# A change to a kernel

A Trainium2 kernel in raw Bass. Each change is traced through the code before it is run; then its result is given, and at the end why.

## The inputs

The reference program's inputs, by name, type and shape:

~~~text
L0_attn_hidden_states: float32 [2, 2048, 128]
L0_attn_rel_pos: float32 [1]
L0_attn_Wq: float32 [128, 128]
L0_attn_Wk: float32 [128, 128]
L0_attn_Wv: float32 [128, 128]
L0_attn_Wo: float32 [128, 128]
L0_ffn_Wg: float32 [128, 8]
L0_ffn_W1: float32 [8, 128, 256]
L0_ffn_W2: float32 [8, 256, 128]
~~~

## The kernel

This version passes the check below. Parts that the changes do not touch are left out, as marked.

~~~python
from contextlib import ExitStack
import concourse.bass as bass
from concourse import mybir
F32 = mybir.dt.float32
F32R = mybir.dt.float32r
U32 = mybir.dt.uint32
ALU = mybir.AluOpType
ACT = mybir.ActivationFunctionType
AX_X = mybir.AxisListType.X
P = 128
HEADS = 8
DH = P // HEADS
CHUNK = 64
PAIRS = HEADS // 2
PW = 2 * DH
TILE = 512
GROUPS = TILE // P
CHUNKS = TILE // CHUNK
EXPERTS = 8
HIDDEN = 256
HALVES = HIDDEN // P
LN_EPS = 1e-5
TOP_EPS = 1e-8
BIG = 3.4028234e38
PARTS = 4
DMA = 16
C_IDENT = 0
C_DECAY = C_IDENT + P
C_DQ = C_DECAY + HEADS * CHUNK
C_DK = C_DQ + CHUNK
C_EVEN = C_DK + P
C_ODD = C_EVEN + 1
C_DS = C_ODD + 1
C_SMASK = C_DS + 1
C_LOW = C_SMASK + PW
C_HIGH = C_LOW + 8
C_IOTA = C_HIGH + 8
C_MHALF = C_IOTA + EXPERTS
C_HALF = C_MHALF + GROUPS
C_ALL = C_HALF + GROUPS * 2
class Tile:
    def __init__(self, pair, k, first):
        self.pair, self.k, self.first = pair, k, first
        self.index = pair * 2 + k
        self.parity = k % 2
        self.exists = first >= 0
    def back(self, n):
        return Tile(self.pair, self.k - n, self.first - n)
    def count(self, per_tile, n=None):
        return self.pair * (2 * per_tile) + (self.k * per_tile + (per_tile if n is None else n))
    def count2(self, per_tile):
        return self.pair * per_tile + (self.k // 2 + 1) * per_tile
def tile(n):
    return Tile(n // 2, n % 2, n)
NONE = Tile(0, -9, -9)
def build(nc, x, wq, wk, wv, wo, wg, w1, w2, constants, scratch, out):
# ... lines 57 to 62 left out
    with ExitStack() as ctx:
        def sb(name, shape, dt=F32):
            return ctx.enter_context(nc.sbuf_tensor(name, shape, dt))
        def sem(name):
            return ctx.enter_context(nc.semaphore(name))
        cst = sb("cst", [P, C_ALL])
        w_attn = sb("w_attn", [P, 4, P])
# ... lines 70 to 79 left out
        rstd = sb("rstd", [P, 2, GROUPS])
        xn1 = sb("xn1", [P, GROUPS, P])
        xn1_t = sb("xn1_t", [P, TILE])
        q_m = sb("q_m", [P, 2, TILE])
        q_d = sb("q_d", [P, TILE])
        k_t = sb("k_t", [P, TILE])
        k_d = sb("k_d", [P, GROUPS, P])
        v_z = sb("v_z", [P, GROUPS * PAIRS, 4, DH])
        attn = sb("attn", [P, PAIRS, GROUPS, 2, CHUNK])
        state = sb("state", [P, CHUNKS + 1, PW])
        state_m = sb("state_m", [P, CHUNKS, PW])
        o_t = sb("o_t", [P, GROUPS, 2, CHUNK])
        x2 = sb("x2", [P, 2, GROUPS, P])
        xn2 = sb("xn2", [P, GROUPS, P])
        x_hi = sb("x_hi", [P, 2, TILE], F32R)
        x_lo = sb("x_lo", [P, 2, TILE], F32R)
        top = sb("top", [P, GROUPS])
        logits = sb("logits", [P, GROUPS, EXPERTS])
# ... lines 98 to 110 left out
        scale = sb("scale", [P, 2, EXPERTS, TILE])
# ... lines 112 to 114 left out
        act_f = sb("act_f", [P, 2, HALVES, TILE])
        act_hi = sb("act_hi", [P, 4, HALVES, TILE], F32R)
        act_lo = sb("act_lo", [P, 4, HALVES, TILE], F32R)
        y_t = sb("y_t", [P, GROUPS, P])
        out_sb = sb("out_sb", [P, GROUPS, P])
        h_ps = ctx.enter_context(nc.psum_tensor("h_ps", [P, 2, HALVES, TILE], F32))
        y_ps = ctx.enter_context(nc.psum_tensor("y_ps", [P, TILE], F32))
        bank = [ctx.enter_context(nc.psum_tensor(f"bank{i}", [P, TILE], F32)) for i in range(3)]
        score_bank = (bank[0], bank[1], bank[2], bank[0])
        chunk_bank = (bank[1], bank[2])
        first_loaded = sem("first_loaded")
        w1_loaded, w2_loaded, wg_loaded = sem("w1_loaded"), sem("w2_loaded"), sem("wg_loaded")
        hi_split, lo_split = sem("hi_split"), sem("lo_split")
        zeroed = sem("zeroed")
        x_loaded = [sem(f"x_loaded{i}") for i in range(2)]
        norm_step = [sem(f"norm_step{i}") for i in range(2)]
        variance_ready = [sem(f"variance_ready{i}") for i in range(2)]
        rstd_ready = [sem(f"rstd_ready{i}") for i in range(2)]
        xn1_ready = sem("xn1_ready")
        t1_done = sem("t1_done")
        xn1_t_ready = sem("xn1_t_ready")
        q_done, k_done, v_done, kt_done = sem("q_done"), sem("k_done"), sem("v_done"), sem("kt_done")
        q_m_ready = sem("q_m_ready")
        q_d_ready = sem("q_d_ready")
        k_t_ready = sem("k_t_ready")
        k_d_ready = sem("k_d_ready")
        v_z_ready = sem("v_z_ready")
        qk_done = sem("qk_done")
        attn_ready = sem("attn_ready")
        u_done = sem("u_done")
        state_step = sem("state_step")
        state_ready = sem("state_ready")
        av_done = sem("av_done")
        o_t_ready = sem("o_t_ready")
        wo_done = sem("wo_done")
        x2_ready = sem("x2_ready")
# ... lines 151 to 160 left out
        combine_ready = sem("combine_ready")
        root_ready = sem("root_ready")
        root_t_done = sem("root_t_done")
        root_t_ready = sem("root_t_ready")
# ... lines 165 to 179 left out
        ROUTER_STEPS = 9
        ident = cst[:, C_IDENT:C_IDENT + P]
        def wait_apart(eng, semaphore, value):
            eng.wait_ge(semaphore, value)
            eng.sem_inc(passed[eng.engine], 1)
        def chunk_of(ap, c):
            return ap[..., CHUNK * c:CHUNK * (c + 1)]
        def ring(t, e, n):
            return (EXPERTS * t.parity + e) % n
        def steps(eng, run):
            run(NONE, tile(0))
            run(tile(0), tile(1))
            if LOOP:
                with eng.Fori(0, (tiles - 2) // 2) as pair:
                    run(Tile(pair, 1, 1), Tile(pair, 2, 2))
                    run(Tile(pair, 2, 2), Tile(pair, 3, 3))
            else:
                for n in range(1, tiles - 1):
                    run(tile(n), tile(n + 1))
            run(tile(tiles - 1), NONE)
            run(tile(tiles), NONE)
        block = ctx.enter_context(nc.Block())
        @block.sync
        def _(sp):
            sp.dma_start(x_in[:, 0], x_t[0]).then_inc(x_loaded[0], DMA)
            sp.dma_start(cst[:], constants).then_inc(first_loaded, DMA)
            for n, w in enumerate((wq, wk, wv, wo)):
                sp.dma_start(w_attn[:, n], w).then_inc(first_loaded, DMA)
            sp.dma_start(x_in[:, 1], x_t[1]).then_inc(x_loaded[1], DMA)
            sp.sem_inc(out_free, DMA)
            def scales(t):
                wait_apart(sp, root_t_ready, t.count(1))
                if t.back(2).exists:
                    for j in range(PARTS):
                        sp.wait_ge(scale_loaded[t.parity][j], t.back(2).count2(DMA))
                sp.dma_start(scratch[t.parity].rearrange("(r p) -> r p", p=P), combine_t[:]).then_inc(root_stored, DMA)
                wait_apart(sp, root_stored, t.count(DMA))
                if t.back(2).exists:
                    sp.wait_ge(act_s_ready, t.back(2).count(EXPERTS))
                for j in range(PARTS):
                    part = slice(j * row // PARTS, (j + 1) * row // PARTS)
                    sp.dma_start(scale[:, t.parity].rearrange("p e n -> p (e n)")[:, part],
                                 scratch[t.parity, part].partition_broadcast(P)).then_inc(scale_loaded[t.parity][j], DMA)
            def load(t):
                wait_apart(sp, x2_ready, t.back(2).count(1))
                sp.dma_start(x_in[:, t.parity], x_t[bass.ds(t.index, 1)].rearrange("a p g d -> p (a g) d")
                             ).then_inc(x_loaded[t.parity], DMA)
            def store(t):
                wait_apart(sp, out_ready, t.count(1))
                sp.dma_start(out_t[bass.ds(t.index, 1)].rearrange("a p g d -> p (a g) d"), out_sb[:]
                             ).then_inc(out_free, DMA)
            def both(t):
                scales(t)
                load(Tile(t.pair, t.k + 2, t.first + 2))
                if t.back(1).exists:
                    store(t.back(1))
            both(tile(0))
            both(tile(1))
            if LOOP:
                with sp.Fori(1, tiles // 2 - 1) as pair:
                    both(Tile(pair, 0, 2))
                    both(Tile(pair, 1, 3))
            else:
                for n in range(2, tiles - 2):
                    both(tile(n))
            for n in range(tiles - 2, tiles):
                scales(tile(n))
                store(tile(n - 1))
            store(tile(tiles - 1))
            sp.wait_ge(out_free, DMA * (tiles + 1))
        @block.tensor
        def _(pe):
            def keep_warm(n):
                for _ in range(n):
                    pe.matmul(h_ps[:, 0, 0, 0:256], zeros[:, 0:P], zeros[:], start=True, stop=True)
# ... lines 255 to 294 left out
            def project_qk(a):
                pe.wait_ge(xn1_t_ready, a.count(1))
                if a.back(1).exists:
                    pe.wait_ge(x_lo_ready, a.back(1).count(1))
                pe.matmul(bank[1][:], w_attn[:, 0], xn1_t[:], start=True, stop=True).then_inc(q_done, 1)
                if a.back(1).exists:
                    pe.wait_ge(logits_ready, a.back(1).count(1))
                pe.matmul(bank[2][:], w_attn[:, 1], xn1_t[:], start=True, stop=True).then_inc(k_done, 1)
            def project_v(a):
                for g in range(GROUPS):
                    last = pe.matmul(bank[0][:, P * g:P * (g + 1)], xn1_t[:, P * g:P * (g + 1)], w_attn[:, 2],
                                     start=True, stop=True)
                last.then_inc(v_done, 1)
            def transpose_k(a):
                pe.wait_ge(q_d_ready, a.count(1))
                pe.wait_ge(k_t_ready, a.count(1))
                for g in range(GROUPS):
                    last = pe.transpose(bank[1][:, P * g:P * (g + 1)], k_t[:, P * g:P * (g + 1)], ident)
                last.then_inc(kt_done, 1)
            def scores(a, pair, f):
                if pair == 0:
                    pe.wait_ge(v_z_ready, a.count(1))
                if pair == 1:
                    pe.wait_ge(k_d_ready, a.count(1))
                if pair == 2 and f.exists:
                    pe.wait_ge(root_t_ready, f.count(1))
                if pair == 3:
                    pe.wait_ge(attn_ready, a.count(PAIRS, 1))
                b = score_bank[pair]
                rows = slice(PW * pair, PW * (pair + 1))
                for g in range(GROUPS):
                    for c in range(2):
                        last = pe.matmul(b[CHUNK * c:CHUNK * (c + 1), P * g:P * (g + 1)],
                                         chunk_of(k_t[rows], 2 * g + c), chunk_of(q_m[rows], 2 * g + c),
                                         start=(g == 0), stop=(g == GROUPS - 1), skip_group_check=True)
                last.then_inc(qk_done, 1)
            def state_updates(a):
                wait_apart(pe, attn_ready, a.count(PAIRS, 3))
                for g in range(GROUPS):
                    for pair in range(PAIRS):
                        for c in range(2):
                            rows = slice(CHUNK * c, CHUNK * (c + 1))
                            cols = slice(PW * pair, PW * (pair + 1))
                            last = pe.matmul(chunk_bank[c][cols, PW * g:PW * (g + 1)], k_d[rows, g, cols],
                                             v_z[rows, PAIRS * g + pair, ::3], start=(g == 0),
                                             stop=(g == GROUPS - 1), skip_group_check=True)
                last.then_inc(u_done, 1)
            def outputs(a, groups):
                if 0 in groups:
                    pe.wait_ge(attn_ready, a.count(PAIRS))
                    wait_apart(pe, state_ready, a.count(1))
                for g in groups:
                    for j in range(2):
                        for pair in range(PAIRS):
                            for c in range(2):
                                rows = slice(CHUNK * c, CHUNK * (c + 1))
                                pe.matmul(chunk_bank[c][PW * pair:PW * (pair + 1), CHUNK * g:CHUNK * (g + 1)],
                                          v_z[rows, PAIRS * g + pair, 2 * j:2 * j + 2], attn[rows, pair, g, j],
                                          start=(g == 0 and j == 0), stop=False, skip_group_check=True)
                for g in groups:
                    for c in range(2):
                        for pair in range(PAIRS):
                            rows = slice(PW * pair, PW * (pair + 1))
                            last = pe.matmul(chunk_bank[c][rows, CHUNK * g:CHUNK * (g + 1)], state_m[rows, 2 * g + c],
                                             chunk_of(q_d[rows], 2 * g + c), start=False,
                                             stop=(g == GROUPS - 1), skip_group_check=True)
                if GROUPS - 1 in groups:
                    last.then_inc(av_done, 1)
            def project_out(a, p):
                if p.exists:
                    pe.wait_ge(out_ready, p.count(1))
                pe.wait_ge(o_t_ready, a.count(1))
                for g in range(GROUPS):
                    last = pe.matmul(bank[0][:, P * g:P * (g + 1)], o_t[:, g], w_attn[:, 3], start=True, stop=True)
                last.then_inc(wo_done, 1)
            def transpose_xn2(a):
                pe.wait_ge(xn2_ready, a.count(1))
                for g in range(GROUPS):
                    last = pe.transpose(bank[1][:, P * g:P * (g + 1)], xn2[:, g], ident)
                last.then_inc(t2_done, 1)
            def route(a):
                if a.first == 0:
                    pe.wait_ge(hi_split, 2)
                    pe.wait_ge(lo_split, 2)
                pe.wait_ge(x_hi_ready, a.count(1))
                pe.wait_ge(x_lo_ready, a.count(1))
                for g in range(GROUPS):
                    o = bank[2][:, EXPERTS * g:EXPERTS * (g + 1)]
                    hi, lo = (part[:, a.parity, P * g:P * (g + 1)] for part in (x_hi, x_lo))
                    pe.matmul(o, lo, wg_hi[:], start=True, stop=False)
                    pe.matmul(o, hi, wg_lo[:], start=False, stop=False)
                    last = pe.matmul(o, hi, wg_hi[:], start=False, stop=True)
                last.then_inc(router_done, 1)
            def transpose_roots(f):
                pe.wait_ge(combine_ready, f.count(1))
                pe.transpose(bank[2][0:EXPERTS * GROUPS, 0:P], combine_r[:].rearrange("p e g -> p (e g)"), ident
                             ).then_inc(root_t_done, 1)
            def transpose_y(p, a):
                if not p.exists:
                    return
                if a.exists:
                    pe.wait_ge(attn_ready, a.count(PAIRS))
                elif p.first == tiles - 2:
                    pe.wait_ge(x2_ready, tiles)
                else:
                    pe.wait_ge(out_ready, p.back(1).count(1))
                pe.wait_ge(y_t_ready, p.count(1))
                for g in range(GROUPS):
                    last = pe.transpose(bank[0][:, P * g:P * (g + 1)], y_t[:, g], ident)
                last.then_inc(yt_done, 1)
            def run(f, a):
                p = f.back(1)
                on = f.exists and f.first < tiles
                def expert(do, n):
                    if n >= 0 and on:
                        do(f, n)
                    if n < 0 and p.exists:
                        do(p, EXPERTS + n)
                def w2_slot(n):
                    if n % EXPERTS:
                        expert(w2_low, n - 1)
                    expert(w2_high, n)
                def warm(n):
                    if not f.exists:
                        keep_warm(n)
# ... lines 420 to 429 left out
                    project_v(a)
                w2_slot(-3)
                if a.exists:
                    transpose_k(a)
                expert(w1_product, 0)
                if on:
                    transpose_roots(f)
                if a.exists:
                    scores(a, 0, f)
                    scores(a, 1, f)
# ... lines 440 to 450 left out
                transpose_y(p, a)
                w2_slot(0)
                if a.exists:
                    outputs(a, (0, 1))
                expert(w1_product, 3)
                if a.exists:
                    outputs(a, (2, 3))
                warm(WARM[2])
                w2_slot(1)
                if a.exists:
# ... lines 461 to 468 left out
                warm(WARM[4])
            pe.wait_ge(zeroed, 1)
            keep_warm(WARM[5])
            pe.wait_ge(first_loaded, 5 * DMA)
            steps(pe, run)
        @block.vector
        def _(dve):
# ... lines 476 to 492 left out
            def statistics_x(a):
                dve.wait_ge(x_loaded[a.parity], a.count2(DMA))
                norm_statistics(a, 0, x_in[:, a.parity])
            def normalise_x(a):
                if a.back(1).exists:
                    dve.wait_ge(t1_done, a.back(1).count(1))
                normalise(a, 0, x_in[:, a.parity], xn1, xn1_ready)
            def scale_h(t, e):
                if e % (EXPERTS // PARTS) == 0:
                    dve.wait_ge(scale_loaded[t.parity][e // (EXPERTS // PARTS)], t.count2(DMA))
                dve.wait_ge(h_done, t.count(EXPERTS, e + 1))
                if EXPERTS * t.first + e >= 2:
                    dve.wait_ge(act_f_ready, t.count(EXPERTS, e - 1))
                nc.vector.scalar_tensor_tensor(
                    out=act_s[:, ring(t, e, 2)], in0=h_ps[:, ring(t, e, 2)], scalar=0.0,
                    in1=scale[:, t.parity, e].unsqueeze(1).to_broadcast([P, HALVES, TILE]),
                    op0=ALU.max, op1=ALU.mult).then_inc(act_s_ready, 1)
            def decay_q(a):
                dve.wait_ge(q_m_ready, a.count(1))
                if a.back(1).exists:
                    dve.wait_ge(av_done, a.back(1).count(1))
                nc.vector.tensor_tensor(
                    q_d[:].rearrange("p (c i) -> p c i", i=CHUNK), bank[1][:].rearrange("p (c i) -> p c i", i=CHUNK),
                    cst[:, C_DQ:C_DQ + CHUNK].unsqueeze(1).to_broadcast([P, CHUNKS, CHUNK]), ALU.mult
                ).then_inc(q_d_ready, 1)
            def low(t, e):
                dve.wait_ge(act_f_ready, t.count(EXPERTS, e + 1))
                if EXPERTS * t.first + e >= 4:
                    dve.wait_ge(y_done, t.count(EXPERTS, e - 3))
                nc.vector.tensor_tensor(act_lo[:, ring(t, e, 4), 1], act_f[:, ring(t, e, 2), 1],
                                        act_hi[:, ring(t, e, 4), 1].bitcast(F32), ALU.subtract
                                        ).then_inc(act_lo2_ready, 1)
            def copy_v(a):
                dve.wait_ge(v_done, a.count(1))
                nc.vector.tensor_copy(v_z[:, :, ::3], bank[0][:].rearrange("p (n h d) -> p n h d", h=2, d=DH)
                                      ).then_inc(v_z_ready, 1)
            def decay_k(a):
                dve.wait_ge(kt_done, a.count(1))
                nc.vector.tensor_tensor(
                    k_d[:], bank[1][:].rearrange("p (g d) -> p g d", d=P),
                    cst[:, C_DK:C_DK + P].unsqueeze(1).to_broadcast([P, GROUPS, P]), ALU.mult
                ).then_inc(k_d_ready, 1)
            def decay_scores(a, pair):
                dve.wait_ge(qk_done, a.count(PAIRS, pair + 1))
                table = cst[:, C_DECAY + P * pair:C_DECAY + P * (pair + 1)]
                nc.vector.tensor_tensor(
                    attn[:, pair].rearrange("p g j i -> p g (j i)"),
                    score_bank[pair][:].rearrange("p (g n) -> p g n", n=P),
                    table.unsqueeze(1).to_broadcast([P, GROUPS, P]), ALU.mult).then_inc(attn_ready, 1)
            def scan_states(a):
                if a.back(1).exists:
                    dve.wait_ge(state_step, a.back(1).count(CHUNKS + 1))
                else:
                    dve.wait_ge(zeroed, 3)
                nc.vector.tensor_scalar(state[:, 0], state[:, CHUNKS], cst[:, bass.ds(a.index + C_LOW, 1)],
                                        cst[:, bass.ds(a.index + C_HIGH, 1)], ALU.max, ALU.min
                                        ).then_inc(state_step, 1)
                dve.wait_ge(u_done, a.count(1))
                for c in range(CHUNKS):
                    dve.wait_ge(state_step, a.count(CHUNKS + 1, c + 1))
                    nc.vector.scalar_tensor_tensor(
                        out=state[:, c + 1], in0=state[:, c], scalar=cst[:, C_DS:C_DS + 1],
                        in1=chunk_bank[c % 2][:, PW * (c // 2):PW * (c // 2 + 1)], op0=ALU.mult, op1=ALU.add
                    ).then_inc(state_step, 1)
                dve.wait_ge(state_step, a.count(CHUNKS + 1))
                nc.vector.tensor_tensor(
                    state_m[:], state[:, 0:CHUNKS],
                    cst[:, C_SMASK:C_SMASK + PW].unsqueeze(1).to_broadcast([P, CHUNKS, PW]), ALU.mult
                ).then_inc(state_ready, 1)
            def add_attention(a):
                dve.wait_ge(wo_done, a.count(1))
                nc.vector.tensor_tensor(x2[:, a.parity], bank[0][:].rearrange("p (g d) -> p g d", d=P),
                                        x_in[:, a.parity], ALU.add).then_inc(x2_ready, 1)
                dve.wait_ge(x2_ready, a.count(1))
            def low_x(a):
                dve.wait_ge(x_hi_ready, a.count(1))
                nc.vector.tensor_tensor(x_lo[:, a.parity], bank[1][:], x_hi[:, a.parity].bitcast(F32), ALU.subtract
                                        ).then_inc(x_lo_ready, 1)
# ... lines 571 to 577 left out
            def by_expert(ap):
                return ap.unsqueeze(2).to_broadcast([P, GROUPS, EXPERTS])
            def choose(a):
                done = [0]
                def step(ins):
                    ins.then_inc(router_step, 1)
                    done[0] += 1
                def after(n):
                    dve.wait_ge(router_step, a.count(ROUTER_STEPS, n))
# ... lines 587 to 609 left out
                nc.vector.tensor_tensor(share[:], best[:, :, 0:2], r_denom[:].unsqueeze(2).to_broadcast([P, GROUPS, 2]),
                                        ALU.mult).then_inc(share_ready, 1)
                assert done[0] == ROUTER_STEPS - 1
            def spread_roots(a):
# ... lines 614 to 621 left out
                nc.vector.tensor_tensor(combine_r[:].rearrange("p e g -> p g e"), spread[:, 0], spread[:, 1],
                                        ALU.add).then_inc(combine_ready, 1)
            def add_experts(p):
                dve.wait_ge(yt_done, p.count(1))
                dve.wait_ge(out_free, p.count(DMA))
                nc.vector.tensor_tensor(out_sb[:], bank[0][:].rearrange("p (g d) -> p g d", d=P), x2[:, p.parity],
                                        ALU.add).then_inc(out_ready, 1)
            def run(f, a):
                p = f.back(1)
                on = f.exists and f.first < tiles
                def expert(do, n):
                    if n >= 0 and on:
                        do(f, n)
                    if n < 0 and p.exists:
                        do(p, EXPERTS + n)
# ... lines 637 to 687 left out
                expert(low, 3)
            nc.vector.memset(zeros[:], 0.0).then_inc(zeroed, 1)
            nc.vector.memset(v_z[:], 0.0).then_inc(zeroed, 1)
            nc.vector.memset(state[:, CHUNKS], 0.0).then_inc(zeroed, 1)
            dve.wait_ge(first_loaded, 5 * DMA)
            dve.wait_ge(zeroed, 3)
            steps(dve, run)
        @block.scalar
        def _(act):
            act.wait_ge(zeroed, 1)
            nc.scalar.activation(table_load[:], zeros[:, 0:1], ACT.Exp)
            act.wait_ge(first_loaded, 5 * DMA)
            act.dma_start(wg_in[:], wg).then_inc(wg_loaded, DMA)
            act.dma_start(w1_in[:], w1.rearrange("e d h -> d e h")).then_inc(w1_loaded, DMA)
            act.dma_start(w2_in[:], w2.rearrange("e (n h) d -> h (e n) d", h=P)).then_inc(w2_loaded, DMA)
            def square(t, e):
                act.wait_ge(act_s_ready, t.count(EXPERTS, e + 1))
                if EXPERTS * t.first + e >= 4:
                    act.wait_ge(y_done, t.count(EXPERTS, e - 3))
                nc.scalar.activation(act_hi[:, ring(t, e, 4)], act_s[:, ring(t, e, 2)], ACT.Square
                                     ).then_inc(act_hi_ready, 1)
                if EXPERTS * t.first + e >= 2:
                    act.wait_ge(act_lo1_ready, t.count(EXPERTS, e - 1))
                    act.wait_ge(act_lo2_ready, t.count(EXPERTS, e - 1))
                nc.scalar.activation(act_f[:, ring(t, e, 2)], act_s[:, ring(t, e, 2)], ACT.Square
                                     ).then_inc(act_f_ready, 1)
            def copy_xn1(a):
                act.wait_ge(t1_done, a.count(1))
                if a.back(1).exists:
                    act.wait_ge(v_done, a.back(1).count(1))
                nc.scalar.copy(xn1_t[:], bank[0][:]).then_inc(xn1_t_ready, 1)
            def mask_q(a):
                act.wait_ge(q_done, a.count(1))
                nc.scalar.activation(q_m[:, 0], bank[1][:], ACT.Copy, scale=cst[:, C_EVEN:C_EVEN + 1])
                nc.scalar.activation(q_m[:, 1], bank[1][:], ACT.Copy, scale=cst[:, C_ODD:C_ODD + 1]
                                     ).then_inc(q_m_ready, 1)
            def copy_k(a):
                act.wait_ge(k_done, a.count(1))
                nc.scalar.copy(k_t[:], bank[2][:]).then_inc(k_t_ready, 1)
            def copy_y(p):
                act.wait_ge(y_done, p.count(EXPERTS))
                if p.back(1).exists:
                    act.wait_ge(yt_done, p.back(1).count(1))
                nc.scalar.copy(y_t[:].rearrange("p g n -> p (g n)"), y_ps[:]).then_inc(y_t_ready, 1)
            def copy_o(a):
                act.wait_ge(av_done, a.count(1))
                for c in range(2):
                    last = nc.scalar.copy(o_t[:, :, c], chunk_bank[c][:, 0:TILE // 2].rearrange("p (g i) -> p g i", i=CHUNK))
                last.then_inc(o_t_ready, 1)
            def high_x(a):
                act.wait_ge(t2_done, a.count(1))
                if a.back(2).exists:
                    act.wait_ge(h_done, a.back(2).count(EXPERTS))
                nc.scalar.copy(x_hi[:, a.parity], bank[1][:]).then_inc(x_hi_ready, 1)
            def exponentiate(a):
                act.wait_ge(logits_ready, a.count(1))
                nc.scalar.activation(expd[:], logits[:], ACT.Exp).then_inc(expd_ready, 1)
            def high_weights(loaded, hi, whole):
                act.wait_ge(loaded, DMA)
                nc.scalar.copy(hi[:], whole[:]).then_inc(hi_split, 1)
            def copy_roots(a):
                act.wait_ge(root_t_done, a.count(1))
                if a.back(1).exists:
                    act.wait_ge(root_stored, a.back(1).count(DMA))
                nc.scalar.copy(combine_t[:], bank[2][0:EXPERTS * GROUPS, 0:P]).then_inc(root_t_ready, 1)
            def run(f, a):
                p = f.back(1)
                on = f.exists and f.first < tiles
                def expert(do, n):
                    if n >= 0 and on:
                        do(f, n)
                    if n < 0 and p.exists:
                        do(p, EXPERTS + n)
# ... lines 761 to 763 left out
                if on:
                    exponentiate(f)
                if a.exists:
                    mask_q(a)
                    copy_k(a)
                expert(square, -2)
                if on:
                    copy_roots(f)
                if a.exists and a.first == 0:
                    high_weights(w1_loaded, w1_hi, w1_in)
                    high_weights(wg_loaded, wg_hi, wg_in)
# ... lines 775 to 786 left out
                expert(square, 4)
            act.wait_ge(first_loaded, 5 * DMA)
            steps(act, run)
        @block.gpsimd
        def _(pool):
            def low(t, e):
                pool.wait_ge(act_f_ready, t.count(EXPERTS, e + 1))
                if EXPERTS * t.first + e >= 4:
                    pool.wait_ge(y_done, t.count(EXPERTS, e - 3))
                nc.gpsimd.tensor_tensor(act_lo[:, ring(t, e, 4), 0], act_f[:, ring(t, e, 2), 0],
                                        act_hi[:, ring(t, e, 4), 0].bitcast(F32), ALU.subtract
                                        ).then_inc(act_lo1_ready, 1)
            def root_variance(t, which):
                pool.wait_ge(variance_ready[which], t.count(1))
                nc.gpsimd.tensor_tensor(rstd[:, which], variance[:, which], cst[:, C_MHALF:C_MHALF + GROUPS], ALU.pow
                                        ).then_inc(rstd_ready[which], 1)
            def root_shares(t):
                pool.wait_ge(share_ready, t.count(1))
                nc.gpsimd.tensor_tensor(root[:].rearrange("p g n -> p (g n)"), share[:].rearrange("p g n -> p (g n)"),
                                        cst[:, C_HALF:C_HALF + GROUPS * 2], ALU.pow).then_inc(root_ready, 1)
            def split(hi, lo, whole, n):
                pool.wait_ge(hi_split, n)
                nc.gpsimd.tensor_tensor(lo[:], whole[:], hi[:].bitcast(F32), ALU.subtract).then_inc(lo_split, 1)
            def run(f, a):
                p = f.back(1)
                on = f.exists and f.first < tiles
                def expert(do, n):
                    if n >= 0 and on:
                        do(f, n)
                    if n < 0 and p.exists:
                        do(p, EXPERTS + n)
                if a.exists and a.first != 1:
                    root_variance(a, 0)
                expert(low, -4)
                expert(low, -3)
                if on:
                    root_shares(f)
                if a.exists and a.first == 0:
                    split(w1_hi, w1_lo, w1_in, 1)
                    split(wg_hi, wg_lo, wg_in, 2)
                    split(w2_hi, w2_lo, w2_in, 3)
                    root_variance(tile(1), 0)
                for e in range(-2, 3):
                    expert(low, e)
                if a.exists:
                    root_variance(a, 1)
                expert(low, 3)
            pool.wait_ge(first_loaded, 5 * DMA)
            steps(pool, run)
LOOP = True
WARM = (2,7,2,10,3,12)
def constant_table():
    import numpy as np
    gamma = 1.0 - np.exp2(-5.0 - np.arange(HEADS))
    i = np.arange(CHUNK)
    t = np.zeros((P, C_ALL), np.float64)
    t[:, C_IDENT:C_IDENT + P] = np.eye(P)
    diff = i[None, :] - i[:, None]
    decay = np.where(diff >= 0, gamma[:, None, None] ** np.maximum(diff, 0), 0.0) * DH ** -0.5
    t[:, C_DECAY:C_DECAY + HEADS * CHUNK] = np.tile(decay.transpose(1, 0, 2).reshape(CHUNK, -1), (2, 1))
    head = np.arange(P) // DH
    t[:, C_DQ:C_DQ + CHUNK] = gamma[head][:, None] ** (i[None, :] + 1) * DH ** -0.5
    t[:, C_DK:C_DK + P] = np.tile(gamma[head][None, :] ** (CHUNK - 1 - i[:, None]), (2, 1))
    t[:, C_EVEN] = head % 2 == 0
    t[:, C_ODD] = head % 2 == 1
    t[:, C_DS] = gamma[head] ** CHUNK
    t[:, C_SMASK:C_SMASK + PW] = (head % 2)[:, None] == (np.arange(PW) // DH)[None, :]
    fresh = np.arange(8) % 4 == 0
    t[:, C_LOW:C_LOW + 8] = np.where(fresh, 0.0, -BIG)
    t[:, C_HIGH:C_HIGH + 8] = np.where(fresh, 0.0, BIG)
    t[:, C_IOTA:C_IOTA + EXPERTS] = np.arange(EXPERTS)
    t[:, C_MHALF:C_MHALF + GROUPS] = -0.5
    t[:, C_HALF:C_HALF + GROUPS * 2] = 0.5
    return t.astype(np.float32)
def kernel(**inputs):
    import numpy as np
# ... lines 863 to 869 left out
    args = {k: nc.dram_tensor(k, a.shape, F32, kind="ExternalInput").ap() for k, a in arrays.items()}
    scratch = nc.dram_tensor("scratch", (2, EXPERTS * TILE), F32, kind="Internal").ap()
    out = nc.dram_tensor("out", arrays["x"].shape, F32, kind="ExternalOutput").ap()
# ... lines 873 to 876 left out
~~~

## The check

Each version is built for the chip and then run in the instruction-level simulator with its race detector on. The run must end, and the outputs must be finite and agree with the reference within bounds. A version can fail by a data race, a semaphore race, a deadlock, NaN or inf, wrong values, a read of memory that it has not written, or a refusal by the build. The simulator fills memory that was never written with NaN and refuses most reads of bytes that still belong to an earlier tile.

## Change 1, to the kernel above

~~~diff
--- before.py
+++ after.py
@@ -26,13 +26,12 @@
 DMA = 16
 C_IDENT = 0
 C_DECAY = C_IDENT + P
-C_DQ = C_DECAY + HEADS * CHUNK
+C_DQ = C_DECAY + PAIRS * CHUNK
 C_DK = C_DQ + CHUNK
-C_EVEN = C_DK + P
+C_EVEN = C_DK + P // 2
 C_ODD = C_EVEN + 1
 C_DS = C_ODD + 1
-C_SMASK = C_DS + 1
-C_LOW = C_SMASK + PW
+C_LOW = C_DS + 1
 C_HIGH = C_LOW + 8
 C_IOTA = C_HIGH + 8
 C_MHALF = C_IOTA + EXPERTS
@@ -80,15 +79,14 @@
         rstd = sb("rstd", [P, 2, GROUPS])
         xn1 = sb("xn1", [P, GROUPS, P])
         xn1_t = sb("xn1_t", [P, TILE])
-        q_m = sb("q_m", [P, 2, TILE])
+        q_t = sb("q_t", [P, TILE])
         q_d = sb("q_d", [P, TILE])
-        k_t = sb("k_t", [P, TILE])
-        k_d = sb("k_d", [P, GROUPS, P])
-        v_z = sb("v_z", [P, GROUPS * PAIRS, 4, DH])
-        attn = sb("attn", [P, PAIRS, GROUPS, 2, CHUNK])
+        k_m = sb("k_m", [P, 2, TILE])
+        k_z = sb("k_z", [P, CHUNKS, PAIRS, 2, DH])
+        v_z = sb("v_z", [P, CHUNKS, PAIRS, 2, DH])
+        attn = sb("attn", [P, PAIRS, CHUNKS, CHUNK])
         state = sb("state", [P, CHUNKS + 1, PW])
-        state_m = sb("state_m", [P, CHUNKS, PW])
-        o_t = sb("o_t", [P, GROUPS, 2, CHUNK])
+        o_t = sb("o_t", [P, TILE])
         x2 = sb("x2", [P, 2, GROUPS, P])
         xn2 = sb("xn2", [P, GROUPS, P])
         x_hi = sb("x_hi", [P, 2, TILE], F32R)
@@ -121,7 +119,6 @@
         y_ps = ctx.enter_context(nc.psum_tensor("y_ps", [P, TILE], F32))
         bank = [ctx.enter_context(nc.psum_tensor(f"bank{i}", [P, TILE], F32)) for i in range(3)]
         score_bank = (bank[0], bank[1], bank[2], bank[0])
-        chunk_bank = (bank[1], bank[2])
         first_loaded = sem("first_loaded")
         w1_loaded, w2_loaded, wg_loaded = sem("w1_loaded"), sem("w2_loaded"), sem("wg_loaded")
         hi_split, lo_split = sem("hi_split"), sem("lo_split")
@@ -133,17 +130,18 @@
         xn1_ready = sem("xn1_ready")
         t1_done = sem("t1_done")
         xn1_t_ready = sem("xn1_t_ready")
-        q_done, k_done, v_done, kt_done = sem("q_done"), sem("k_done"), sem("v_done"), sem("kt_done")
-        q_m_ready = sem("q_m_ready")
+        q_done, k_done = sem("q_done"), sem("k_done")
+        v_tok_done, k_tok_done = sem("v_tok_done"), sem("k_tok_done")
+        q_t_ready = sem("q_t_ready")
         q_d_ready = sem("q_d_ready")
-        k_t_ready = sem("k_t_ready")
-        k_d_ready = sem("k_d_ready")
-        v_z_ready = sem("v_z_ready")
+        k_m_ready = sem("k_m_ready")
+        k_z_ready = sem("k_z_ready")
+        v_even_ready = sem("v_even_ready")
+        v_odd_ready = sem("v_odd_ready")
         qk_done = sem("qk_done")
         attn_ready = sem("attn_ready")
         u_done = sem("u_done")
         state_step = sem("state_step")
-        state_ready = sem("state_ready")
         av_done = sem("av_done")
         o_t_ready = sem("o_t_ready")
         wo_done = sem("wo_done")
@@ -300,72 +298,67 @@
                 if a.back(1).exists:
                     pe.wait_ge(logits_ready, a.back(1).count(1))
                 pe.matmul(bank[2][:], w_attn[:, 1], xn1_t[:], start=True, stop=True).then_inc(k_done, 1)
+            def by_token(b, n, done):
+                for c in range(CHUNKS):
+                    for h in range(2):
+                        w = w_attn[:, n].rearrange("p (m h d) -> p m h d", h=2, d=DH)[:, :, h]
+                        last = pe.matmul(b[CHUNK * h:CHUNK * (h + 1), CHUNK * c:CHUNK * (c + 1)],
+                                         chunk_of(xn1_t, c), w, start=True, stop=True)
+                last.then_inc(done, 1)
             def project_v(a):
-                for g in range(GROUPS):
-                    last = pe.matmul(bank[0][:, P * g:P * (g + 1)], xn1_t[:, P * g:P * (g + 1)], w_attn[:, 2],
-                                     start=True, stop=True)
-                last.then_inc(v_done, 1)
-            def transpose_k(a):
+                by_token(bank[0], 2, v_tok_done)
+            def project_k(a):
                 pe.wait_ge(q_d_ready, a.count(1))
-                pe.wait_ge(k_t_ready, a.count(1))
-                for g in range(GROUPS):
-                    last = pe.transpose(bank[1][:, P * g:P * (g + 1)], k_t[:, P * g:P * (g + 1)], ident)
-                last.then_inc(kt_done, 1)
+                by_token(bank[1], 1, k_tok_done)
             def scores(a, pair, f):
                 if pair == 0:
-                    pe.wait_ge(v_z_ready, a.count(1))
+                    wait_apart(pe, k_m_ready, a.count(1))
+                    wait_apart(pe, v_even_ready, a.count(1))
+                    wait_apart(pe, v_odd_ready, a.count(1))
                 if pair == 1:
-                    pe.wait_ge(k_d_ready, a.count(1))
+                    wait_apart(pe, k_z_ready, a.count(1))
                 if pair == 2 and f.exists:
-                    pe.wait_ge(root_t_ready, f.count(1))
+                    wait_apart(pe, root_t_ready, f.count(1))
                 if pair == 3:
-                    pe.wait_ge(attn_ready, a.count(PAIRS, 1))
+                    wait_apart(pe, attn_ready, a.count(PAIRS, 1))
                 b = score_bank[pair]
                 rows = slice(PW * pair, PW * (pair + 1))
-                for g in range(GROUPS):
-                    for c in range(2):
-                        last = pe.matmul(b[CHUNK * c:CHUNK * (c + 1), P * g:P * (g + 1)],
-                                         chunk_of(k_t[rows], 2 * g + c), chunk_of(q_m[rows], 2 * g + c),
-                                         start=(g == 0), stop=(g == GROUPS - 1), skip_group_check=True)
+                for c in range(CHUNKS):
+                    for h in range(2):
+                        last = pe.matmul(b[CHUNK * h:CHUNK * (h + 1), CHUNK * c:CHUNK * (c + 1)],
+                                         chunk_of(k_m[rows, h], c), chunk_of(q_t[rows], c),
+                                         start=(c == 0), stop=(c == CHUNKS - 1), skip_group_check=True)
                 last.then_inc(qk_done, 1)
             def state_updates(a):
-                wait_apart(pe, attn_ready, a.count(PAIRS, 3))
-                for g in range(GROUPS):
+                wait_apart(pe, attn_ready, a.count(PAIRS, 2))
+                for c in range(CHUNKS):
                     for pair in range(PAIRS):
-                        for c in range(2):
-                            rows = slice(CHUNK * c, CHUNK * (c + 1))
-                            cols = slice(PW * pair, PW * (pair + 1))
-                            last = pe.matmul(chunk_bank[c][cols, PW * g:PW * (g + 1)], k_d[rows, g, cols],
-                                             v_z[rows, PAIRS * g + pair, ::3], start=(g == 0),
-                                             stop=(g == GROUPS - 1), skip_group_check=True)
+                        last = pe.matmul(bank[1][PW * pair:PW * (pair + 1), PW * c:PW * (c + 1)],
+                                         k_z[:, c, pair], v_z[:, c, pair], start=(c == 0),
+                                         stop=(c == CHUNKS - 1), skip_group_check=True)
                 last.then_inc(u_done, 1)
-            def outputs(a, groups):
-                if 0 in groups:
-                    pe.wait_ge(attn_ready, a.count(PAIRS))
-                    wait_apart(pe, state_ready, a.count(1))
-                for g in groups:
-                    for j in range(2):
-                        for pair in range(PAIRS):
-                            for c in range(2):
-                                rows = slice(CHUNK * c, CHUNK * (c + 1))
-                                pe.matmul(chunk_bank[c][PW * pair:PW * (pair + 1), CHUNK * g:CHUNK * (g + 1)],
-                                          v_z[rows, PAIRS * g + pair, 2 * j:2 * j + 2], attn[rows, pair, g, j],
-                                          start=(g == 0 and j == 0), stop=False, skip_group_check=True)
-                for g in groups:
-                    for c in range(2):
-                        for pair in range(PAIRS):
-                            rows = slice(PW * pair, PW * (pair + 1))
-                            last = pe.matmul(chunk_bank[c][rows, CHUNK * g:CHUNK * (g + 1)], state_m[rows, 2 * g + c],
-                                             chunk_of(q_d[rows], 2 * g + c), start=False,
-                                             stop=(g == GROUPS - 1), skip_group_check=True)
-                if GROUPS - 1 in groups:
-                    last.then_inc(av_done, 1)
+            def outputs_within(a):
+                wait_apart(pe, attn_ready, a.count(PAIRS))
+                for c in range(CHUNKS):
+                    for pair in range(PAIRS):
+                        pe.matmul(bank[2][PW * pair:PW * (pair + 1), CHUNK * c:CHUNK * (c + 1)],
+                                  v_z[:, c, pair], attn[:, pair, c], start=(c == 0), stop=False,
+                                  skip_group_check=True)
+            def outputs_across(a):
+                wait_apart(pe, state_step, a.count(CHUNKS + 1))
+                for c in range(CHUNKS):
+                    for pair in range(PAIRS):
+                        rows = slice(PW * pair, PW * (pair + 1))
+                        last = pe.matmul(bank[2][rows, CHUNK * c:CHUNK * (c + 1)], state[rows, c],
+                                         chunk_of(q_d[rows], c), start=False, stop=(c == CHUNKS - 1),
+                                         skip_group_check=True)
+                last.then_inc(av_done, 1)
             def project_out(a, p):
                 if p.exists:
                     pe.wait_ge(out_ready, p.count(1))
                 pe.wait_ge(o_t_ready, a.count(1))
                 for g in range(GROUPS):
-                    last = pe.matmul(bank[0][:, P * g:P * (g + 1)], o_t[:, g], w_attn[:, 3], start=True, stop=True)
+                    last = pe.matmul(bank[0][:, P * g:P * (g + 1)], o_t[:, P * g:P * (g + 1)], w_attn[:, 3], start=True, stop=True)
                 last.then_inc(wo_done, 1)
             def transpose_xn2(a):
                 pe.wait_ge(xn2_ready, a.count(1))
@@ -385,7 +378,9 @@
                     pe.matmul(o, hi, wg_lo[:], start=False, stop=False)
                     last = pe.matmul(o, hi, wg_hi[:], start=False, stop=True)
                 last.then_inc(router_done, 1)
-            def transpose_roots(f):
+            def transpose_roots(f, a):
+                if a.exists:
+                    pe.wait_ge(k_m_ready, a.count(1))
                 pe.wait_ge(combine_ready, f.count(1))
                 pe.transpose(bank[2][0:EXPERTS * GROUPS, 0:P], combine_r[:].rearrange("p e g -> p (e g)"), ident
                              ).then_inc(root_t_done, 1)
@@ -430,10 +425,10 @@
                     project_v(a)
                 w2_slot(-3)
                 if a.exists:
-                    transpose_k(a)
+                    project_k(a)
                 expert(w1_product, 0)
                 if on:
-                    transpose_roots(f)
+                    transpose_roots(f, a)
                 if a.exists:
                     scores(a, 0, f)
                     scores(a, 1, f)
@@ -451,10 +446,10 @@
                 transpose_y(p, a)
                 w2_slot(0)
                 if a.exists:
-                    outputs(a, (0, 1))
+                    outputs_within(a)
                 expert(w1_product, 3)
                 if a.exists:
-                    outputs(a, (2, 3))
+                    outputs_across(a)
                 warm(WARM[2])
                 w2_slot(1)
                 if a.exists:
@@ -508,7 +503,7 @@
                     in1=scale[:, t.parity, e].unsqueeze(1).to_broadcast([P, HALVES, TILE]),
                     op0=ALU.max, op1=ALU.mult).then_inc(act_s_ready, 1)
             def decay_q(a):
-                dve.wait_ge(q_m_ready, a.count(1))
+                dve.wait_ge(q_t_ready, a.count(1))
                 if a.back(1).exists:
                     dve.wait_ge(av_done, a.back(1).count(1))
                 nc.vector.tensor_tensor(
@@ -523,27 +518,29 @@
                                         act_hi[:, ring(t, e, 4), 1].bitcast(F32), ALU.subtract
                                         ).then_inc(act_lo2_ready, 1)
             def copy_v(a):
-                dve.wait_ge(v_done, a.count(1))
-                nc.vector.tensor_copy(v_z[:, :, ::3], bank[0][:].rearrange("p (n h d) -> p n h d", h=2, d=DH)
-                                      ).then_inc(v_z_ready, 1)
+                dve.wait_ge(v_tok_done, a.count(1))
+                nc.vector.tensor_copy(v_z[0:CHUNK, :, :, 0].rearrange("p c m d -> p (c m) d"),
+                                      bank[0][0:CHUNK].rearrange("p (n d) -> p n d", d=DH)).then_inc(v_even_ready, 1)
             def decay_k(a):
-                dve.wait_ge(kt_done, a.count(1))
-                nc.vector.tensor_tensor(
-                    k_d[:], bank[1][:].rearrange("p (g d) -> p g d", d=P),
-                    cst[:, C_DK:C_DK + P].unsqueeze(1).to_broadcast([P, GROUPS, P]), ALU.mult
-                ).then_inc(k_d_ready, 1)
+                dve.wait_ge(k_tok_done, a.count(1))
+                for h in range(2):
+                    rows = slice(CHUNK * h, CHUNK * (h + 1))
+                    last = nc.vector.tensor_tensor(
+                        k_z[rows, :, :, h], bank[1][rows].rearrange("p (c m d) -> p c m d", m=PAIRS, d=DH),
+                        cst[rows, C_DK:C_DK + P // 2].rearrange("p (m d) -> p m d", d=DH).unsqueeze(1)
+                        .to_broadcast([CHUNK, CHUNKS, PAIRS, DH]), ALU.mult)
+                last.then_inc(k_z_ready, 1)
             def decay_scores(a, pair):
                 dve.wait_ge(qk_done, a.count(PAIRS, pair + 1))
-                table = cst[:, C_DECAY + P * pair:C_DECAY + P * (pair + 1)]
+                table = cst[:, C_DECAY + CHUNK * pair:C_DECAY + CHUNK * (pair + 1)]
                 nc.vector.tensor_tensor(
-                    attn[:, pair].rearrange("p g j i -> p g (j i)"),
-                    score_bank[pair][:].rearrange("p (g n) -> p g n", n=P),
-                    table.unsqueeze(1).to_broadcast([P, GROUPS, P]), ALU.mult).then_inc(attn_ready, 1)
+                    attn[:, pair], score_bank[pair][:].rearrange("p (c i) -> p c i", i=CHUNK),
+                    table.unsqueeze(1).to_broadcast([P, CHUNKS, CHUNK]), ALU.mult).then_inc(attn_ready, 1)
             def scan_states(a):
                 if a.back(1).exists:
                     dve.wait_ge(state_step, a.back(1).count(CHUNKS + 1))
                 else:
-                    dve.wait_ge(zeroed, 3)
+                    dve.wait_ge(zeroed, 4)
                 nc.vector.tensor_scalar(state[:, 0], state[:, CHUNKS], cst[:, bass.ds(a.index + C_LOW, 1)],
                                         cst[:, bass.ds(a.index + C_HIGH, 1)], ALU.max, ALU.min
                                         ).then_inc(state_step, 1)
@@ -552,13 +549,8 @@
                     dve.wait_ge(state_step, a.count(CHUNKS + 1, c + 1))
                     nc.vector.scalar_tensor_tensor(
                         out=state[:, c + 1], in0=state[:, c], scalar=cst[:, C_DS:C_DS + 1],
-                        in1=chunk_bank[c % 2][:, PW * (c // 2):PW * (c // 2 + 1)], op0=ALU.mult, op1=ALU.add
+                        in1=bank[1][:, PW * c:PW * (c + 1)], op0=ALU.mult, op1=ALU.add
                     ).then_inc(state_step, 1)
-                dve.wait_ge(state_step, a.count(CHUNKS + 1))
-                nc.vector.tensor_tensor(
-                    state_m[:], state[:, 0:CHUNKS],
-                    cst[:, C_SMASK:C_SMASK + PW].unsqueeze(1).to_broadcast([P, CHUNKS, PW]), ALU.mult
-                ).then_inc(state_ready, 1)
             def add_attention(a):
                 dve.wait_ge(wo_done, a.count(1))
                 nc.vector.tensor_tensor(x2[:, a.parity], bank[0][:].rearrange("p (g d) -> p g d", d=P),
@@ -688,9 +680,10 @@
                 expert(low, 3)
             nc.vector.memset(zeros[:], 0.0).then_inc(zeroed, 1)
             nc.vector.memset(v_z[:], 0.0).then_inc(zeroed, 1)
+            nc.vector.memset(k_z[:], 0.0).then_inc(zeroed, 1)
             nc.vector.memset(state[:, CHUNKS], 0.0).then_inc(zeroed, 1)
             dve.wait_ge(first_loaded, 5 * DMA)
-            dve.wait_ge(zeroed, 3)
+            dve.wait_ge(zeroed, 4)
             steps(dve, run)
         @block.scalar
         def _(act):
@@ -714,16 +707,22 @@
             def copy_xn1(a):
                 act.wait_ge(t1_done, a.count(1))
                 if a.back(1).exists:
-                    act.wait_ge(v_done, a.back(1).count(1))
+                    act.wait_ge(k_tok_done, a.back(1).count(1))
                 nc.scalar.copy(xn1_t[:], bank[0][:]).then_inc(xn1_t_ready, 1)
-            def mask_q(a):
+            def copy_q(a):
                 act.wait_ge(q_done, a.count(1))
-                nc.scalar.activation(q_m[:, 0], bank[1][:], ACT.Copy, scale=cst[:, C_EVEN:C_EVEN + 1])
-                nc.scalar.activation(q_m[:, 1], bank[1][:], ACT.Copy, scale=cst[:, C_ODD:C_ODD + 1]
-                                     ).then_inc(q_m_ready, 1)
-            def copy_k(a):
+                nc.scalar.copy(q_t[:], bank[1][:]).then_inc(q_t_ready, 1)
+            def mask_k(a):
                 act.wait_ge(k_done, a.count(1))
-                nc.scalar.copy(k_t[:], bank[2][:]).then_inc(k_t_ready, 1)
+                nc.scalar.activation(k_m[:, 0], bank[2][:], ACT.Copy, scale=cst[:, C_EVEN:C_EVEN + 1])
+                nc.scalar.activation(k_m[:, 1], bank[2][:], ACT.Copy, scale=cst[:, C_ODD:C_ODD + 1]
+                                     ).then_inc(k_m_ready, 1)
+            def copy_v(a):
+                act.wait_ge(v_tok_done, a.count(1))
+                if a.first == 0:
+                    act.wait_ge(zeroed, 4)
+                nc.scalar.copy(v_z[CHUNK:P, :, :, 1].rearrange("p c m d -> p (c m) d"),
+                               bank[0][CHUNK:P].rearrange("p (n d) -> p n d", d=DH)).then_inc(v_odd_ready, 1)
             def copy_y(p):
                 act.wait_ge(y_done, p.count(EXPERTS))
                 if p.back(1).exists:
@@ -731,9 +730,7 @@
                 nc.scalar.copy(y_t[:].rearrange("p g n -> p (g n)"), y_ps[:]).then_inc(y_t_ready, 1)
             def copy_o(a):
                 act.wait_ge(av_done, a.count(1))
-                for c in range(2):
-                    last = nc.scalar.copy(o_t[:, :, c], chunk_bank[c][:, 0:TILE // 2].rearrange("p (g i) -> p g i", i=CHUNK))
-                last.then_inc(o_t_ready, 1)
+                nc.scalar.copy(o_t[:], bank[2][:]).then_inc(o_t_ready, 1)
             def high_x(a):
                 act.wait_ge(t2_done, a.count(1))
                 if a.back(2).exists:
@@ -764,8 +761,9 @@
                 if on:
                     exponentiate(f)
                 if a.exists:
-                    mask_q(a)
-                    copy_k(a)
+                    copy_q(a)
+                    mask_k(a)
+                    copy_v(a)
                 expert(square, -2)
                 if on:
                     copy_roots(f)
@@ -843,14 +841,15 @@
     t[:, C_IDENT:C_IDENT + P] = np.eye(P)
     diff = i[None, :] - i[:, None]
     decay = np.where(diff >= 0, gamma[:, None, None] ** np.maximum(diff, 0), 0.0) * DH ** -0.5
-    t[:, C_DECAY:C_DECAY + HEADS * CHUNK] = np.tile(decay.transpose(1, 0, 2).reshape(CHUNK, -1), (2, 1))
+    by_parity = decay.reshape(PAIRS, 2, CHUNK, CHUNK).transpose(1, 2, 0, 3)
+    t[:, C_DECAY:C_DECAY + PAIRS * CHUNK] = by_parity.reshape(P, -1)
     head = np.arange(P) // DH
     t[:, C_DQ:C_DQ + CHUNK] = gamma[head][:, None] ** (i[None, :] + 1) * DH ** -0.5
-    t[:, C_DK:C_DK + P] = np.tile(gamma[head][None, :] ** (CHUNK - 1 - i[:, None]), (2, 1))
+    decay_k = (gamma[:, None] ** (CHUNK - 1 - i[None, :])).reshape(PAIRS, 2, CHUNK).transpose(1, 2, 0)
+    t[:, C_DK:C_DK + P // 2] = np.repeat(decay_k.reshape(P, PAIRS), DH, axis=1)
     t[:, C_EVEN] = head % 2 == 0
     t[:, C_ODD] = head % 2 == 1
     t[:, C_DS] = gamma[head] ** CHUNK
-    t[:, C_SMASK:C_SMASK + PW] = (head % 2)[:, None] == (np.arange(PW) // DH)[None, :]
     fresh = np.arange(8) % 4 == 0
     t[:, C_LOW:C_LOW + 8] = np.where(fresh, 0.0, -BIG)
     t[:, C_HIGH:C_HIGH + 8] = np.where(fresh, 0.0, BIG)
~~~

### Trace

1. The diff, in order.
- Constants: the decay table becomes 256 wide, `C_DK` 64 wide, `C_SMASK` goes.
- Buffers: `q_m`→`q_t`, `k_t`→`k_m`, `k_d`→`k_z`; `v_z`, `attn` and `o_t` reshaped; `state_m` and `chunk_bank` gone.
- Semaphores: seven replaced by seven (`v_tok_done`, `k_tok_done`, `q_t_ready`, `k_m_ready`, `k_z_ready`, `v_even_ready`, `v_odd_ready`).
- PE: `by_token` into bank[0] and bank[1]; `scores`, `state_updates` (bank[1]), `outputs_within`/`outputs_across` (bank[2]), extra wait in `transpose_roots`.
- DVE: half `copy_v`, two-part `decay_k`, new `decay_scores` shape, scan from bank[1], `zeroed` 4.
- ACT: `copy_q`, `mask_k`, half `copy_v`, one `copy_o`, `copy_xn1` on `k_tok_done`.
- Host tables.

2. Space and names. In words per partition: `q_m` −512, `k_m` +512, `k_z` +512, `state_m` −256, `cst` −(256+64+32). The net is −96, and the semaphore count is unchanged. DVE's `run` is left out, but `copy_v`, `decay_k` and `decay_scores` keep their names there. Whether an unseen line names a removed buffer is not judged.

3. Tables. `decay` is [head, key, query]; reshaped to (4,2,64,64) and transposed (1,2,0,3) it is [parity, key, pair, query], so 128×256. The slice `C_DECAY + CHUNK * pair` matches score partition 64h+key and column query. `decay_k` becomes [2,64,4], then 128×4, repeated by 16: 128×64 in (m d) order, as `decay_k` on DVE reads it. `C_EVEN = C_DK + P // 2` begins right after.

4. Values by layout. `by_token` takes columns of head 2m+h and puts token i of chunk c at partition 64h+i, column 64c+16m+d. `copy_v` views the bank as n=4c+m; the merge "(c m)" has strides 128 = 4·32, legal. Partitions 0–63 go to slot 0 and 64–127 to slot 1, and the other slots stay zero. Then k_z[:, c, pair]ᵀ·v_z[:, c, pair] is a 32×32 block diagonal, because each parity half has zeros in the other's columns. Does dropping `state_m`'s mask leave cross-head terms? No: the state starts as zero, is scaled per row, and receives only block-diagonal updates. Output row 32·pair+16h+d is the natural channel and column 64c+i the natural token, so `o_t[:, P * g:P * (g + 1)]` is right.

5. Accumulation bits. In `outputs_within`, c=0 sets start once per pair, each pair being its own quadrant of bank[2]. The Trainium skill's PSUM page says that start clears the bits over the bank in the written quadrants, so c=1..7 overwrite their own columns, and `outputs_across` with start=False adds where bits are set. Between the two calls stands only `expert(w1_product, 3)`; its body is left out. `scores` starts once per 64-row half, `state_updates` once per quadrant. Every `by_token` product is complete in itself, in columns disjoint within its 64-partition half. `outputs_across` uses four row tiles, but in four different quadrants.

6. Bank[0]. `project_v` follows `project_qk`, which waited `xn1_t_ready`, so ACT has read the transposes. Then DVE reads partitions 0–63 and ACT 64–127, perhaps together. Is that a bank conflict? The two use different quadrants, and the PSUM page of the Trainium skill records such pairs as clean. `scores(0)` waits both `v_even_ready` and `v_odd_ready`; `scores(3)` waits `attn_ready` 1; `transpose_y` waits all four.

7. Bank[1]. q is read by ACT, then by DVE after `q_t_ready`. `project_k` waits `q_d_ready`, which covers both reads. `scores(1)` waits `k_z_ready`. `state_updates` waits `attn_ready` 4k+2: pair 1 is read by then, and only bank[1] is written, so the lowered count suffices. The scan's reads end before `state_step` 9, awaited by `outputs_across`, before `transpose_xn2`.

8. Bank[2]. The removed `k_t_ready` wait guarded k's evacuation. `transpose_roots` now waits `k_m_ready`, set by the second `mask_k` activation; without roots, `scores(0)` waits it. `scores(2)` waits `root_t_ready`, `outputs_within` waits `attn_ready` 4. `copy_o` signals `o_t_ready` before `project_out`, ahead of `route`.

9. Reuse of SBUF. `xn1_t` now has `project_k` as last reader, and `copy_xn1` waits `k_tok_done` of the previous tile. `q_t`, `k_m`, `v_z` and `k_z` are rewritten after `q_done`, `k_done`, `v_tok_done` and `k_tok_done` of the next tile, all issued on PE after the old readers; the tensor-engine page of the Trainium skill states that matmuls complete in program order.

10. The riskiest new read: PE now reads `state` itself. `scan_states(a)` writes `state[:, 0]` before its `u_done` wait, waiting only for DVE's own `state_step`. Can this hit `outputs_across(a-1)`? `decay_q(a)` waits `av_done` of a−1. DVE's order is left out, yet `decay_q(a)` has to precede the scan: the scan's `u_done` needs `attn_ready`, which needs scores, which stand after `project_k`'s `q_d_ready` wait. So DVE has passed `av_done` by then. For a=1 that is value 1, for a=2 value 2.

11. Zeroing. Memsets give `zeroed` 1 to 4; PE needs 1 only for `zeros`. DVE waits 4 before `steps`, and ACT's first `copy_v` waits 4. Thus no memset overlaps a copy, and zero halves are written before use. Both halves of `decay_k` must land before `k_z_ready`, yet only the second increments it. The second begins at quadrant 2 while the first began at 0, so by the vector-engine page it is held until the first finishes.

12. Operands. `decay_k` has three free dims, with PSUM and SBUF inputs on the same start partition. Moving operands with split free dims were already used with `::3`. Column offsets 32·pair and 64h are tile positions. No new narrow PSUM write or GpSimd PSUM access appears.

13. Deadlock. ACT `copy_v` now stands before `square(-2)` and waits `v_tok_done`. PE up to `k_done` could not need `square(-2)`, as `copy_k` already stood ahead of it. `project_v` precedes `w2_slot(-3)`, whose high part needs square −3. Lines 420–429, ahead of `project_v`, are not shown. `transpose_roots` waits `k_m_ready`, produced before `copy_v`. No cycle shows.

14. Nothing found fails. The riskiest access is PE's direct read of `state`, closed by `dve.wait_ge(av_done, a.back(1).count(1))` in `decay_q`. Residual doubt is the shared bank[0] read and the unseen run order. The forecast is a pass.

Verdict before the run: it passes the check (chance of passing: 83 in 100).

### Result

The version passed the check.

## Why change 1 passed

A near version failed with a data race:

~~~text
PsumBankConflict: PSUM bank conflict (core 0): PE WRITE(bank2) and the earlier Activation READ(bank2) both use PSUM bank 7, partitions 0-31, and nothing orders them: the earlier instruction is Activation instruction #19 and engine PE is only synchronized with Activation instructions through #17.
Prior Instruction I-2729 : ACT Activation out=[dt.float32@k_m_set+512:[[1024, 128], [1, 512]]] in=[dt.float32@bank2_set:[[512, 128], [1, 512]], 0, dt.float32@cst_set+513:[[551, 128], [1, 1]], 0] func=ActivationFunctionType.Copy  update:S[k_m_ready]++1
[cut]
~~~

From that version to this one:

~~~diff
--- before.py
+++ after.py
@@ -379,5 +379,7 @@
                     last = pe.matmul(o, hi, wg_hi[:], start=False, stop=True)
                 last.then_inc(router_done, 1)
-            def transpose_roots(f):
+            def transpose_roots(f, a):
+                if a.exists:
+                    pe.wait_ge(k_m_ready, a.count(1))
                 pe.wait_ge(combine_ready, f.count(1))
                 pe.transpose(bank[2][0:EXPERTS * GROUPS, 0:P], combine_r[:].rearrange("p e g -> p (e g)"), ident
@@ -427,5 +429,5 @@
                 expert(w1_product, 0)
                 if on:
-                    transpose_roots(f)
+                    transpose_roots(f, a)
                 if a.exists:
                     scores(a, 0, f)
~~~

The place where the near version broke is bank[2] between k's projection and the roots. PE writes k there, `mask_k` reads it twice on ACT, then `transpose_roots` writes `bank[2][0:EXPERTS * GROUPS, 0:P]`, which is partitions 0–31.

In the kernel before the change, `transpose_k` ran earlier on PE and held `pe.wait_ge(k_t_ready, a.count(1))`, so k had left bank[2]. `project_k` keeps only the `q_d_ready` wait, which covers `copy_q` but not `mask_k`. The new line `pe.wait_ge(k_m_ready, a.count(1))` in `transpose_roots` restores the order. `k_m_ready` is raised by the second activation of `mask_k`.

The near version lacks exactly that line. Its message names that activation: it writes `k_m_set+512`, reads `bank2_set`, and is Activation #19, while PE is synchronized only through #17. The printed part does not show the PE instruction. It is likely the root transpose, since bank2 and partitions 0-31 match it.

The rule comes from the message (same bank, same partitions, nothing orders them). The Trainium skill's PSUM page agrees: two engines on one bank and quadrant at once collide. When no roots are transposed, `wait_apart(pe, k_m_ready, a.count(1))` in `scores` comes before the next printed write to bank[2].

The trace in hindsight. The forecast was right. Step 8 decided it: it named the removed `k_t_ready` wait and the new `k_m_ready` wait that replaces it in `transpose_roots`. Step 14 ranked the direct read of `state` as riskiest instead; step 10's argument for that read holds. Recounted: words −512+512+512−256−352 = −96; seven semaphores out and seven in.



Step 13 rested partly on left-out bodies: "whose high part needs square −3" concerns `w2_high`. Step 5 left the `w1_product` body between the two output calls open, and step 2 left DVE's `run` open. For the simulator, the pass settles these doubts and the shared bank[0] read of step 6; it settles nothing about the chip.

To carry over. When a change removes a step on PE, list the waits that went with it and, for each PSUM bank they guarded, find the next write to that bank on PE, including writes by unrelated work such as a small transpose into its first partitions.
